# A change to a kernel

A Trainium2 kernel in raw Bass. Each change is traced through the code before it is run; then its result is given, and at the end why.

## The inputs

From the reference program:

~~~python
kernel_name = 'mk_seq_preln_d2_jaxref_r4_8c3e23'
~~~

The reference program's inputs, by name, type and shape:

~~~text
L0_attn_x: float32 [2, 2048, 256]
L0_attn_Wq: float32 [256, 256]
L0_attn_bq: float32 [256]
L0_attn_Wk: float32 [256, 64]
L0_attn_bk: float32 [64]
L0_attn_Wv: float32 [256, 64]
L0_attn_bv: float32 [64]
L0_attn_Wo: float32 [256, 256]
L0_attn_bo: float32 [256]
L0_attn_g1: float32 [256]
L0_attn_b1: float32 [256]
L0_attn_Wf1: float32 [256, 1024]
L0_attn_bf1: float32 [1024]
L0_attn_Wf2: float32 [1024, 256]
L0_attn_bf2: float32 [256]
L0_attn_g2: float32 [256]
L0_attn_b2: float32 [256]
L0_ffn_wqkv: float32 [2, 256, 1536]
L0_ffn_q_scale: float32 [2, 64]
L0_ffn_k_scale: float32 [2, 64]
L0_ffn_wo: float32 [2, 512, 256]
L0_ffn_ln_g: float32 [2, 256]
L0_ffn_ln_b: float32 [2, 256]
L0_ffn_w1: float32 [2, 256, 1364]
L0_ffn_b1: float32 [2, 1364]
L0_ffn_w2: float32 [2, 682, 256]
L0_ffn_b2: float32 [2, 256]
L1_attn_ln_w: float32 [256]
L1_attn_ln_b: float32 [256]
L1_attn_uv_w: float32 [1152, 256]
L1_attn_uv_b: float32 [1152]
L1_attn_gamma: float32 [2, 128]
L1_attn_beta: float32 [2, 128]
L1_attn_w: float32 [255]
L1_attn_o_w: float32 [256, 512]
L1_attn_o_b: float32 [256]
L1_ffn_weight: float32 [256, 256]
L1_ffn_alpha: float32 [1]
L1_ffn_bias: float32 [256]
~~~

## The kernel

This version passes the check below. Parts that the changes do not touch are left out, as marked.

~~~python
import math
from collections import Counter
from contextlib import ExitStack
import numpy as np
import concourse.bass as bass
from concourse import mybir
F32 = mybir.dt.float32
F32R = mybir.dt.float32r
ALU = mybir.AluOpType
ACT = mybir.ActivationFunctionType
AX = mybir.AxisListType
P = 128
D = 256
KC = D // P
# ... lines 15 to 19 left out
A_HEADS, A_KV, A_HD, A_WIN = 16, 4, 16, 64
A_GROUP = A_HEADS // A_KV
A_QK = (A_HEADS + A_KV) * A_HD
# ... lines 23 to 33 left out
def turns(order, steps):
    shifts = [shift for _, _, shift in order]
# ... lines 36 to 42 left out
class Ring:
# ... lines 44 to 48 left out
    def out(self, t, job, cols):
        return self.psum[:, self.banks[self.place[t, job][0]], 0:cols]
# ... lines 51 to 68 left out
    def written(self, t, ins, job):
        ins.then_inc(self.full[self.place[t, job][0]], 1)
    def read(self, t, ins, job):
        ins.then_inc(self.drained[self.place[t, job][0]], 1)
class Slots:
# ... lines 74 to 83 left out
    def out(self, use, cols):
        return self.psum[:, self.place[use][0], 0:cols]
# ... lines 86 to 95 left out
    def written(self, ins, use):
        ins.then_inc(self.full[self.place[use][0]], 1)
    def read(self, ins, use):
        ins.then_inc(self.drained[self.place[use][0]], 1)
# ... lines 100 to 115 left out
def layer_a(nc, io, psum, sem, raw):
# ... lines 117 to 143 left out
    with ExitStack() as ctx:
        def sb(n, shape, dt=F32):
            return ctx.enter_context(nc.sbuf_tensor("a1_" + n, shape, dt))
        ident = sb("ident", [P, P])
# ... lines 148 to 150 left out
        gb = sb("gb", [P, 2, KC])
# ... lines 152 to 174 left out
        x_in = [sb(f"x_in{b}", [P, D]) for b in both]
# ... lines 176 to 220 left out
        jobs.update(turn_f=["f"], up=["u"], down=["y"], setup_a=["sa"], setup_f=["sf"])
        ring = Ring(sem, psum, "a1_ring", range(8), [(t, (job, b)) for name, t, b in turns(order["pe"], NT)
                                                     if name in jobs and (t == 0 or not name.startswith("setup"))
                                                     for job in jobs[name]])
# ... lines 225 to 246 left out
        def _(sp):
            sp.dma_start(gb[:, 0, :], io["a_g1"]).then_inc(gb_in, 16)
            sp.dma_start(gb[:, 1, :], io["a_b1"]).then_inc(gb_in, 16)
            sp.dma_start(ident[:], io["ident"]).then_inc(gb_in, 16)
            def load(t, b):
                if t > 0:
                    sp.wait_ge(xn_ready[b], t)
                sp.dma_start(x_in[b][:], io["x0"][b, t * P:(t + 1) * P, :]).then_inc(x_loaded[b], 16)
            def consts(t, _):
# ... lines 256 to 265 left out
                for k in both:
                    for to in ("Y", "Y1"):
                        sp.dma_start(io[to][k, P - 1:P, :], zero[:]).then_inc(zeroed, 16)
            def load_r(t, _):
# ... lines 270 to 274 left out
                for n, of, at in (("w", "b1_wqkv", 9), ("w1", "b2_w1", 10), ("wo", "b1_wo", 11), ("w2", "b2_w2", 12), ("gb", "b2_gb", 13),
                                  ("b1", "b2_b1", 13)):
                    if t == at:
                        sp.dma_start(raw[n][:], io[of][0]).then_inc(raw_in, 16)
# ... lines 279 to 304 left out
        def _(pool):
# ... lines 306 to 318 left out
            def fill(n):
# ... lines 320 to 322 left out
                out, of = ((line[:, 0:at], w_rev[:, 0:1].broadcast_to([P, at])), (line[:, at:at + C_W], w_rev[:]),
                           (line[:, at + C_W:rest], w_rev[:]),
                           (line[:, rest:], w_rev[:, C_W - 1:C_W].broadcast_to([P, C_LINE - rest])))[n]
                pool.tensor_copy(out, of).then_inc(line_filled, 1)
# ... lines 327 to 331 left out
            def with_bias(t, b):
# ... lines 333 to 336 left out
                pool.tensor_tensor(xh_bo[b][:], xh[b][:], bo[:], ALU.add).then_inc(xb_ready[b], 1)
            def rope_(t, b):
                pool.wait_ge(turned[b], t + 1)
                pool.tensor_tensor(q_cos[b][:], q_cos[b][:], q_sin[b][:], ALU.add).then_inc(rope_ready[b], 1)
# ... lines 341 to 344 left out
            def parts_(t, b):
                pool.wait_ge(rope_ready[b], t + 1)
                ring.wait_last_full(pool, t, ("kT", b))
                rows = q_cos[b][:, A_HEADS * A_HD:].rearrange("p (h d) -> p h d", d=A_HD)
                pool.tensor_copy(parts[b][:, A_HEADS:, 0:2, :].bitcast(F32R),
                                 rows[:, :, None, :].broadcast_to([P, A_KV, 2, A_HD])).then_inc(hi_ready[b], 1)
# ... lines 351 to 353 left out
            def norm_f(t, _):
# ... lines 355 to 361 left out
                pool.tensor_tensor(res[:], res_in[:], b2[:, None, :].broadcast_to([P, BATCH, D]), ALU.add).then_inc(r_own, 1)
                pool.wait_ge(r_own, t + 1)
                pool.tensor_tensor(res[:], res[:], x1[:], ALU.add).then_inc(res_ready, 1)
# ... lines 365 to 370 left out
        def _(act):
# ... lines 372 to 375 left out
            for c in range(KC):
                act.activation(shift_rows[:, c, :], ones[:], ACT.Copy, scale=gb[:, 1, c:c + 1]).then_inc(rows_ready, 1)
            act.wait_ge(wqkv_in, 32)
            for c in range(KC):
                act.activation(w_hi[:, c, :], wqkv[:, c, :], ACT.Copy, scale=gb[:, 0, c:c + 1]).then_inc(w_hi_ready, 1)
# ... lines 381 to 399 left out
            def parts_(t, b):
                act.wait_ge(rope_ready[b], t + 1)
                ring.wait_last_full(act, t, ("qb", b))
                rows = q_cos[b][:, 0:A_HEADS * A_HD].rearrange("p (h d) -> p h d", d=A_HD)
                act.activation(parts[b][:, 0:A_HEADS, 0:4:2, :].bitcast(F32R),
                               rows[:, :, None, :].broadcast_to([P, A_HEADS, 2, A_HD]), ACT.Copy).then_inc(hi_ready[b], 1)
# ... lines 406 to 415 left out
            def exps(t, b, ms):
                for n, m in enumerate(ms):
                    act.wait_ge(top_ready[ms[0]][b], 2 * t + n + 1)
                    for j in range(4):
                        h = 4 * m + j
                        ins = act.activation(probs[b][:, h, :], probs[b][:, h, :], ACT.Exp,
                                             bias=neg_top[b][:, h:h + 1], scale=float(A_HD) ** -0.5)
# ... lines 423 to 461 left out
        def _(dve):
# ... lines 463 to 514 left out
            def rope_(t, b):
# ... lines 516 to 518 left out
                rows = ring.out(t, ("qkv", b), A_QK)
# ... lines 520 to 530 left out
            def parts_(t, b):
                dve.wait_ge(hi_ready[b], 2 * t + 2)
                rows = q_cos[b][:].rearrange("p (h d) -> p h d", d=A_HD)
# ... lines 534 to 572 left out
            def out(t, b):
                ring.wait_full(dve, t, ("wo", b))
                dve.wait_ge(xb_ready[b], t + 1)
                dve.wait_ge(xn_f_ready, t)
                dve.wait_ge(res_ready, t)
                ring.read(t, dve.tensor_tensor(x1[:, b, :], ring.out(t, ("wo", b), D), xh_bo[b][:], ALU.add), ("wo", b))
            def moments_f(t, _):
# ... lines 580 to 587 left out
                dve.tensor_scalar(var_f[:], mv_f[:, :, 1], EPS, None, ALU.add).then_inc(var_f_ready, 1)
# ... lines 589 to 610 left out
            def moments_y(t, _):
# ... lines 612 to 619 left out
                dve.tensor_scalar(var_y[:], mv_y[:, :, 1], EPS, None, ALU.add).then_inc(var_y_ready, 1)
# ... lines 621 to 632 left out
        def _(pe):
# ... lines 634 to 712 left out
            def values(t, b):
                pe.wait_ge(v_moved[b], 16 * t)
                pe.wait_ge(v_shifted[b], 16 * t + 16)
                for n in range(2):
# ... lines 717 to 720 left out
                    for h in range(8 * n, 8 * n + 8):
                        for half, v in ((0, v_back[b]), (1, v_now[b])):
                            rows = slice(A_WIN * half, A_WIN * half + A_WIN)
# ... lines 724 to 734 left out
            def out(t, b):
                if ring.apart(t, ("oT", b), ("wo", b)):
                    ring.wait_drained(pe, t, ("oT", b))
                ring.wait_bank(pe, t, ("wo", b))
                for c in range(KC):
                    ins = pe.matmul(ring.out(t, ("wo", b), D), oT[b][:, c, :], wo[:, c, :], start=(c == 0), stop=(c == KC - 1))
                ring.written(t, ins, ("wo", b))
# ... lines 742 to 776 left out
def layer_b(nc, io, psum, sem, raw, early):
# ... lines 778 to 819 left out
    with ExitStack() as ctx:
        def sb(n, shape, dt=F32):
            return ctx.enter_context(nc.sbuf_tensor(f"{name}_sb_{n}", shape, dt))
# ... lines 823 to 826 left out
        def over(n, at, shape):
            return nc.alloc_sbuf_tensor_at(f"{name}_{n}", shape, F32, offset=at)
        ident, ident_place = early["ident"], sb("ident", [P, P])
# ... lines 830 to 846 left out
        w_raw0, wo_raw0, w1_raw0, w2_raw0, gb, b1_raw = (raw[n] for n in ("w", "wo", "w1", "w2", "gb", "b1"))
# ... lines 848 to 893 left out
        jobs.update(turn_f=["f"], up=["w"], down=["y"], bias=["bias"])
        ring = Ring(sem, psum, f"{name}_ring", range(8), [(t, (job, b)) for stage, t, b in turns(order["pe"], steps)
                                                          if stage in jobs and (stage != "bias" or t == 0)
                                                          for job in jobs[stage]])
# ... lines 898 to 916 left out
        def tile_rows(a, t, b, cols=slice(0, D), back=0):
            at = (t % NT + 1) * P - back
            return a[b, at:at + P, cols]
        with ExitStack() as prepare:
# ... lines 921 to 930 left out
            def _(sp):
                for b in both:
                    sp.dma_start(h_in[b][:, 0:P], tile_rows(io["Y"], 0, b, slice(0, P))).then_inc(h_loaded[b], 16)
                    sp.dma_start(h_in[b][:, P:D], tile_rows(io["Y"], 0, b, slice(P, D), 1)).then_inc(h_loaded[b], 16)
# ... lines 935 to 943 left out
            def _(act):
# ... lines 945 to 947 left out
                for c in range(KC):
                    act.activation(w1_hi[:, c, :], w1_raw0[:, c, :], ACT.Copy, scale=gb[:, 0, c:c + 1]).then_inc(raw_hi, 1)
# ... lines 950 to 952 left out
            def _(dve):
# ... lines 954 to 968 left out
                dve.tensor_tensor(b1[:, 0, :], psum[:, 0, 0:n_in], b1_raw[:], ALU.add).then_inc(bias_done, 1)
# ... lines 970 to 978 left out
        def next_part(n):
            if n < 3:
                col = (1, 0, 2)[n]
# ... lines 982 to 985 left out
        def _(sp):
# ... lines 987 to 996 left out
            def residual(t, b):
                ring.wait_last_drained(sp, t, ("wo", b))
                if t >= NT:
                    sp.wait_ge(y2_stored[b], 16 * (t - NT + 1))
                sp.dma_start(res[b][:], tile_rows(io["Y"], t, b)).then_inc(res_loaded[b], 16)
            def load_f(t, b):
# ... lines 1003 to 1013 left out
                sp.dma_start(x_f[:, b, 0:P], tile_rows(io["Y1"], t, b, slice(0, P))).then_inc(f_loaded[b], 16)
                sp.dma_start(x_f[:, b, P:D], tile_rows(io["Y1"], t, b, slice(P, D), 1)).then_inc(f_loaded[b], 16)
# ... lines 1016 to 1028 left out
            def out(t, b):
                ring.wait_drained(sp, t, ("wo", b))
                sp.dma_start(tile_rows(io["Y1"], t, b), y1[b][:]).then_inc(stored[b], 16)
# ... lines 1032 to 1034 left out
            def swap(t, n):
                if t == NT:
                    raw, job = next_part(n)[0], (("k", 1), ("q", 1), ("v", 1), ("wo", 0), ("y", 1))[n]
                    col = (1, 0, 2)[n] if n < 3 else 0
# ... lines 1039 to 1043 left out
            def swap_f(t, m):
                if t == NT:
                    cols = slice(2 * m * P, (2 * m + 2) * P)
                    ring.wait_full(sp, t - 1, ("w", m))
                    sp.dma_start(w1_next[:, :, cols], io["b2_w1"][1][:, :, cols]).then_inc(next_f_in[m], 16)
# ... lines 1049 to 1057 left out
        def _(pool):
            pool.wait_ge(consts_ready, 9)
            def rope_(t, _):
                pool.wait_ge(rope_loaded, 16 * t + 16)
                for b in both:
                    for of in turned:
                        pool.wait_ge(of[b], t)
# ... lines 1065 to 1073 left out
            def project_k(t, b):
# ... lines 1075 to 1080 left out
                pool.tensor_tensor(k, k, qk_sin[b][:, 1, :, :], ALU.add).then_inc(sum_qk[b], 1)
# ... lines 1082 to 1084 left out
            def project_q(t, b):
                pool.wait_ge(turned[0][b], t + 1)
                q = qk_cos[b][:, 0, :, :]
                pool.tensor_tensor(q, q, qk_sin[b][:, 0, :, :], ALU.add).then_inc(qk_ready[b], 1)
# ... lines 1089 to 1107 left out
        def _(act):
            act.wait_ge(consts_ready, 9)
            def load(t, b):
# ... lines 1111 to 1115 left out
                act.dma_start(h_in[b][:, 0:P], tile_rows(io["Y"], t, b, slice(0, P))).then_inc(h_loaded[b], 16)
                act.dma_start(h_in[b][:, P:D], tile_rows(io["Y"], t, b, slice(P, D), 1)).then_inc(h_loaded[b], 16)
# ... lines 1118 to 1191 left out
            def swap_f(t, m):
                if t == NT:
                    act.wait_ge(next_f_in[m], 16)
                    cols = slice(2 * m * P, (2 * m + 2) * P)
# ... lines 1196 to 1202 left out
        def _(dve):
# ... lines 1204 to 1281 left out
            def out(t, b):
                ring.wait_full(dve, t, ("wo", b))
                dve.wait_ge(res_loaded[b], 16 * t + 16)
                dve.wait_ge(stored[b], 16 * t)
                ring.read(t, dve.tensor_tensor(y1[b][:], ring.out(t, ("wo", b), D), res[b][:], ALU.add), ("wo", b))
            def moments(t, _):
# ... lines 1288 to 1294 left out
                dve.tensor_scalar(var[:], mv[:, :, 1], EPS, None, ALU.add).then_inc(var_ready, 1)
# ... lines 1296 to 1323 left out
            def bias(t, _):
                if t == 0:
                    ring.wait_full(dve, t, ("bias", 0))
                    ring.read(t, dve.tensor_tensor(b1[:, 1, :], ring.out(t, ("bias", 0), n_in), b1[:, 1, :], ALU.add), ("bias", 0))
                    ring.wait_drained(dve, t, ("bias", 0))
                    dve.sem_inc(early_done, 1)
            def swap_f(t, m):
                if t == NT:
                    cols = slice(2 * m * P, (2 * m + 2) * P)
# ... lines 1333 to 1343 left out
        def _(pe):
            pe.wait_ge(consts_ready, 9)
            def bias(t, _):
                if t == 0:
                    pe.wait_ge(early_in, 16)
                    ring.wait_bank(pe, t, ("bias", 0))
# ... lines 1350 to 1433 left out
            def turn_o(t, b):
# ... lines 1435 to 1438 left out
                for c in range(pairs):
                    ins = pe.transpose(ring.out(t, ("oT", b), 512)[:, c * P:(c + 1) * P], o_n[b][:, c * P:(c + 1) * P], ident[:])
                ring.written(t, ins, ("oT", b))
            def out(t, b):
                if ring.apart(t, ("oT", b), ("wo", b)):
                    ring.wait_drained(pe, t, ("oT", b))
                if t == NT:
                    pe.wait_ge(next_lo, 4)
                ring.wait_bank(pe, t, ("wo", b))
                for c in range(pairs):
                    ins = product3(pe, ring.out(t, ("wo", b), D), oT_hi[b][:, c, :], oT_lo[b][:, c, :], wo_hi[:, c, :],
                                   wo_lo[:, c, :], c == 0, c == pairs - 1)
                ring.written(t, ins, ("wo", b))
            def turn_f(t, _):
                pe.wait_ge(xn_ready, t + 1)
                ring.wait_bank(pe, t, ("f", 0))
                for c in range(KC):
                    for b in both:
                        ins = pe.transpose(ring.out(t, ("f", 0), 512)[:, c * 256 + b * P:c * 256 + (b + 1) * P],
                                           xn[:, b, c * P:(c + 1) * P], ident[:])
                ring.written(t, ins, ("f", 0))
            def up(t, m):
# ... lines 1461 to 1469 left out
                ring.written(t, ins, ("w", m))
            def down(t, b):
# ... lines 1472 to 1474 left out
                tok = slice(b * P, (b + 1) * P)
# ... lines 1476 to 1480 left out
                ring.written(t, ins, ("y", b))
            in_turns(order["pe"], steps, {"bias": bias, "turn_h": turn_h, "project_k": project_k, "project_q": project_q,
                                      "project_v": project_v, "turn_qk": turn_qk, "scores": scores, "scores2": scores2,
                                      "turn_p": turn_p, "turn_p2": turn_p2, "values": values, "turn_o": turn_o, "out": out,
                                      "turn_f": turn_f, "up": up, "down": down})
# ... lines 1486 to 1498 stand in the diff
    LAG, AHEAD, RING = 3, 3, 3
    last_chunk = LAG + (C_CHUNKS - 1) * NT // 2
    first_slot, last_slot = -4, LAG + C_TILES // 2
    narrow, outputs = (0, 1, 2, 7), (3, 4, 5, 6)
    def step_in(slot):
        for b, begin in enumerate((0, last_chunk)):
            if 0 <= slot - begin < C_STEPS:
                return [C_STEPS * b + slot - begin]
        return []
# ... lines 1508 to 1510 left out
    def pe_order():
        for slot in range(first_slot, last_slot):
            for n in range(2):
# ... lines 1514 to 1516 left out
                if n == 1:
                    for step in step_in(slot + 1):
                        yield "turn_h", step
                        if step == 0:
                            yield "shifts", 0
# ... lines 1522 to 1526 left out
                if n == 0:
                    for step in step_in(slot):
                        yield "base", step
                        yield "u", (step, 0)
                        yield "u", (step, 1)
            for step in step_in(slot):
# ... lines 1533 to 1538 left out
    def bank_uses():
        slot_banks = tuple(range(8))
        for stage, at in pe_order():
            if stage == "scores":
                slot_banks = narrow
            if stage == "values":
                if at % NT == 0:
                    for e in range(C_EC):
                        yield ("o", (at // NT, e)), outputs
            elif stage == "shifts":
                yield ("shifts", 0), slot_banks
                yield ("shifts", 1), slot_banks
            else:
                yield (stage, at), slot_banks
    with ExitStack() as ctx:
        def sb(n, shape, dt=F32):
            return ctx.enter_context(nc.sbuf_tensor(f"c1_{n}", shape, dt))
        def over(n, at, shape, dt=F32):
            return nc.alloc_sbuf_tensor_at(f"c1_{n}", shape, dt, offset=at)
        def here():
            return -(-nc.sbuf_base // 32) * 32
        ident, ident_place = early["ident"], sb("ident", [P, P])
        late_at, late = here(), sb("late", [P, 8 * D + 8 * D])
        early_place = sb("early", [P, 4 * D + 8])
        v_lo_at, v_lo = here(), sb("v_lo", [P, NT, C_E], F32R)
        kern_at, kern_lo = here(), [sb(f"kern_lo{n}", [P, C_CHUNK], F32R) for n in range(RING)]
        v_hi = sb("v_hi", [P, NT, C_E], F32R)
        qk_hi, qk_lo = sb("qk_hi", [P, 2, SEQ], F32R), sb("qk_lo", [P, 2, SEQ], F32R)
        w_hi, w_lo = sb("w_hi", [P, KC, C_PROJ], F32R), sb("w_lo", [P, KC, C_PROJ], F32R)
# ... lines 1568 to 1574 stand in the diff
        x2 = [sb(f"x2{k}", [P, 2, D]) for k in range(2)]
        xn = sb("xn", [P, 2, D])
        r_out = [sb(f"r_out{k}", [P, 2, D]) for k in range(2)]
        rope = sb("rope", [P, 2, C_STEP])
        stats, mv, var, rstd = sb("stats", [P, 2, 6]), sb("mv", [P, 2, 2]), sb("var", [P, 2, 2]), sb("rstd", [P, 2, 2])
        hT_hi = [sb(f"hT_hi{k}", [P, KC, C_STEP], F32R) for k in range(2)]
        hT_lo = [sb(f"hT_lo{k}", [P, KC, C_STEP], F32R) for k in range(2)]
        base = sb("base", [P, 2, C_STEP])
        turned = sb("turned", [P, 2, 2, C_STEP])
        u_out = sb("u_out", [P, C_EC, C_STEP])
        y_stats, y_mv, y_var, y_rstd = sb("y_stats", [P, 4, 6]), sb("y_mv", [P, 4, 2]), sb("y_var", [P, 4]), sb("y_rstd", [P, 4])
        kern_hi = [sb(f"kern_hi{n}", [P, C_CHUNK], F32R) for n in range(RING)]
        v_act = over("v_act", v_lo_at, [P, NT, C_E])
        kern = [over(f"kern{n}", kern_at + 4 * n * C_CHUNK, [P, C_CHUNK]) for n in range(RING)]
        u_in, yT_hi = over("u_in", late_at, [P, C_EC, C_CHUNK]), over("yT_hi", late_at, [P, KC, C_CHUNK], F32R)
        yT_lo = over("yT_lo", late_at + 4096, [P, KC, C_CHUNK], F32R)
        x3, x_out = over("x3", late_at + 8192, [P, 4, D]), over("x_out", late_at + 12288, [P, 4, D])
        b_v_raw = over("b_v_raw", late_at + 10240, [P, C_E])
# ... lines 1593 to 1599 stand in the diff
             "consts_ready", "x_loaded", "summed", "var_ready", "rstd_ready", "xn_ready", "h_hi_ready", "rope_in", "rotated",
             "turned_ready", "q_hi_ready", "q_lo_ready", "v_lo_ready", "r_ready", "u_stored", "scaled", "pool_own"))
        r_stored = [sem(f"c1_r_stored{k}") for k in range(2)]
        (row_in, later_in, rows_ready, w_hi_ready, w_ready, b_ready, bias_in, dve_setup) = (
            sem(f"c1_{n}") for n in ("row_in", "later_in", "rows_ready", "w_hi_ready", "w_ready", "b_ready",
# ... lines 1605 to 1610 left out
        def step_rows(a, n, pad=0):
            at = pad + n % C_STEPS * C_STEP
            return a[n // C_STEPS][at:at + C_STEP, :].rearrange("(w p) d -> p w d", p=P)
# ... lines 1614 to 1619 left out
        def step_cols(n):
            return slice(n % C_STEPS * C_STEP, (n % C_STEPS + 1) * C_STEP)
        @block.sync
        def _(sp):
            def load(n):
                if n > 0:
                    sp.wait_ge(summed, n)
                    sp.dma_start(x_in[:], step_rows(io["X"], n)).then_inc(x_loaded, 16)
                    sp.dma_start(y_in[:], step_rows(io["Y"], n, P)).then_inc(x_loaded, 16)
                if n == 0:
                    sp.dma_start(rope[:], io["c_rope"][:, 0, :, :]).then_inc(rope_in, 16)
                    for dst, src in ((b_raw[:], io["c_b_col"]), (b_v_raw[:], io["c_b_v"].partition_broadcast(P)),
                                     (gamma[:], io["c_gamma"]), (beta[:], io["c_beta"]),
                                     (o_b[:], io["c_o_b"].partition_broadcast(P))):
                        sp.dma_start(dst, src).then_inc(row_in, 16)
                if n == 2:
                    toeplitz = bass.AP(tensor=io["LINE"].tensor, offset=P - 1, ap=[[C_LINE - 1, P], [1, C_SPAN]])
                    sp.dma_start(bias[:, 0:C_SPAN], toeplitz).then_inc(bias_in, 16)
            def u(n):
                ring.wait_drained(sp, ("u", (n, 0)))
                ring.wait_drained(sp, ("u", (n, 1)))
                sp.dma_start(io["U"][n // C_STEPS][:, :, step_cols(n)], u_out[:]).then_inc(u_stored, 16)
            def next_rope(n):
                if n + 1 < BATCH * C_STEPS:
                    sp.wait_ge(rotated, n + 1)
                    sp.dma_start(rope[:], io["c_rope"][:, (n + 1) % C_STEPS, :, :]).then_inc(rope_in, 16)
            def residual(n):
                sp.wait_ge(r_ready, n + 1)
                sp.dma_start(step_rows(io["R"], n), r_out[n % 2][:]).then_inc(r_stored[n % 2], 16)
            def steps_of(g):
                return C_STEPS * (g // C_CHUNKS) + C_CHUNK // C_STEP * (g % C_CHUNKS + 1)
# ... lines 1651 to 1662 left out
                    ring.wait_full(sp, ("turn_y", (g - 1, 1)))
                sp.dma_start(x3[:], chunk_rows(io["R"], g)).then_inc(r_in_done, 16)
            def store(g):
                for n in range(2):
# ... lines 1667 to 1679 stand in the diff
                        if i % NT == 11:
                            load_r(i // NT)
                        if i % NT == 12:
                            load_u(i // NT)
# ... lines 1684 to 1690 left out
        def _(pool):
# ... lines 1692 to 1698 left out
            def sum_(n):
# ... lines 1700 to 1704 left out
                pool.tensor_tensor(x2[n % 2][:], x_in[:], y_in[:], ALU.add).then_inc(summed, 1)
# ... lines 1706 to 1708 left out
            def residual(n):
                pool.wait_ge(xn_ready, n + 1)
                if n == 0:
                    pool.wait_ge(row_in, 80)
                r = r_out[n % 2]
                pool.tensor_tensor(r[:], x2[n % 2][:], r[:], ALU.add).then_inc(pool_own, 1)
                pool.wait_ge(pool_own, n + 1)
                pool.tensor_tensor(r[:], r[:], o_b[:, None, :].broadcast_to([P, 2, D]), ALU.add).then_inc(r_ready, 1)
            def base_(n):
                pool.wait_ge(rotated, n + 1)
                pool.tensor_tensor(turned[:, :, 0, :], turned[:, :, 0, :], turned[:, :, 1, :], ALU.add).then_inc(turned_ready, 1)
# ... lines 1720 to 1723 left out
            def add_bias(g):
# ... lines 1725 to 1727 left out
                pool.tensor_tensor(x_out[:], x3[:], d_bias[:, None, :].broadcast_to([P, 4, D]), ALU.add).then_inc(biased, 1)
# ... lines 1729 to 1738 left out
            for slot in range(first_slot, last_slot):
                tile(tile_in(slot, 0) + AHEAD - 1)
                for n in step_in(slot):
                    base_(n)
                for n in step_in(slot + 2):
                    moments(n)
                for n in step_in(slot + 1):
                    residual(n)
                for n in step_in(slot + 3):
# ... lines 1748 to 1752 left out
        def _(act):
            for dst, src in ((d_w[:], io["d_w"]), (alpha[:], io["d_alpha"].partition_broadcast(P)),
# ... lines 1755 to 1757 left out
            for c in range(KC):
                act.activation(shift_rows[:, c, :], ones[:], ACT.Copy, scale=gb[:, 1, c:c + 1]).then_inc(rows_ready, 1)
            for c in range(KC):
                act.activation(w_hi[:, c, :], w_raw[:, c, :], ACT.Copy, scale=gb[:, 0, c:c + 1]).then_inc(w_hi_ready, 1)
# ... lines 1762 to 1765 left out
                act.activation(hT_hi[n % 2][:], ring.out(("turn_h", n), 512).rearrange("p (c q) -> p c q", c=KC), ACT.Copy)\
                   .then_inc(h_hi_ready, 1)
            def base_(n):
                if n == 0:
# ... lines 1770 to 1778 stand in the diff
                    act.wait_ge(q_lo_ready, n)
                for k in range(2):
                    for a in range(2):
                        ins = act.activation(turned[:, k, a, :], base[:, a, :], ACT.Identity, bias=beta[:, k, a:a + 1],
                                             scale=gamma[:, k, a:a + 1])
                ins.then_inc(scaled, 1)
            def u(n, m):
                if n > 0 and m == 0:
                    act.wait_ge(u_stored, 16 * n)
                ring.wait_full(act, ("u", (n, m)))
                for k in (2 * m, 2 * m + 1):
                    ins = act.activation(u_out[:, k, :], ring.out(("u", (n, m)), 512)[:, (k % 2) * C_STEP:(k % 2 + 1) * C_STEP],
                                         ACT.Silu, bias=b_col[:, k:k + 1])
                ring.read(ins, ("u", (n, m)))
            def v(n, w):
# ... lines 1794 to 1796 left out
                act.activation(v_act[:, 2 * (n % C_STEPS) + w, :], ring.out(("v", (n, w)), C_E), ACT.Silu)
                ring.read(act.activation(v_hi[:, 2 * (n % C_STEPS) + w, :], ring.out(("v", (n, w)), C_E), ACT.Silu), ("v", (n, w)))
# ... lines 1799 to 1815 left out
            for slot in range(first_slot, last_slot):
                for n in step_in(slot - 1):
                    v(n, 1)
                tile(tile_in(slot, 0) + AHEAD - 1)
                for n in step_in(slot):
# ... lines 1821 to 1824 left out
                for n in step_in(slot + 1):
                    turn_h(n)
                for n in step_in(slot):
# ... lines 1828 to 1832 left out
        def _(dve):
            own = Links(dve, dve_own)
            dve.wait_ge(consts_ready, 5)
            def moments(n):
# ... lines 1837 to 1843 left out
                dve.tensor_scalar(var[:, :, 0], mv[:, :, 1], EPS, None, ALU.add)
                dve.tensor_scalar(var[:, :, 1], mv[:, :, 1], 1.0 + EPS, EPS * EPS, ALU.mult, ALU.add).then_inc(var_ready, 1)
# ... lines 1846 to 1853 left out
                        ins = dve.tensor_scalar(out[:, w, :], x2[n % 2][:, w, :], mv[:, w, 0:1], rstd[:, w, k:k + 1],
                                                ALU.subtract, ALU.mult)
                ins.then_inc(xn_ready, 1)
            def weights():
                for c in range(KC):
# ... lines 1859 to 1868 stand in the diff
                dve.sem_inc(b_ready, 2)
                dve.tensor_copy(b_rows[:], b_v_raw[:]).then_inc(b_ready, 1)
                dve.wait_ge(b_ready, 3)
                dve.tensor_tensor(b_rows[32:64, :], b_v_raw[32:64, :], b_rows[32:64, :].bitcast(F32), ALU.subtract).then_inc(b_ready, 1)
            def signs():
                setup = Links(dve, dve_setup)
                dve.wait_ge(later_in, 64)
                setup.link(dve.tensor_reduce(total[:], d_w[:], AX.XY, ALU.add, apply_absolute_value=True))
# ... lines 1877 to 1881 left out
                setup.link(dve.tensor_scalar(above[:], d_w[:], delta[:, 0:1], None, ALU.is_gt))
                setup.link(dve.tensor_scalar(below[:], d_w[:], delta[:, 1:2], None, ALU.is_lt))
# ... lines 1884 to 1903 left out
            def kern_of(i):
# ... lines 1905 to 1910 left out
                ring.read(dve.scalar_tensor_tensor(out=kern[i % RING][:], in0=ring.out(("scores", i), C_CHUNK),
                                                   scalar=float(C_S) ** -0.5, in1=bias[:, at:at + C_CHUNK],
                                                   op0=ALU.mult, op1=ALU.add), ("scores", i))
# ... lines 1914 to 1922 left out
            def add_residual(g, n):
                dve.wait_ge(r_in_done, 16 * g + 16)
                ring.wait_full(dve, ("project", (g, n)))
                ring.read(dve.tensor_tensor(x3[:, 2 * n:2 * n + 2, :],
                                            ring.out(("project", (g, n)), 2 * D).rearrange("p (w d) -> p w d", w=2),
                                            x3[:, 2 * n:2 * n + 2, :], ALU.add), ("project", (g, n)))
                ring.wait_drained(dve, ("project", (g, n)))
                dve.sem_inc(x3_ready, 1)
            def y_moments(g, _):
# ... lines 1932 to 1937 left out
                dve.tensor_scalar(y_var[:], y_mv[:, :, 1], EPS, None, ALU.add).then_inc(y_var_ready, 1)
# ... lines 1939 to 1948 left out
            def out(g, n):
                ring.wait_full(dve, ("ternary", (g, n)))
                ring.read(dve.scalar_tensor_tensor(
                    out=x_out[:, 2 * n:2 * n + 2, :], in0=ring.out(("ternary", (g, n)), 2 * D).rearrange("p (w d) -> p w d", w=2),
                    scalar=alpha[:, 0:1], in1=x_out[:, 2 * n:2 * n + 2, :], op0=ALU.mult, op1=ALU.add), ("ternary", (g, n)))
# ... lines 1954 to 1963 left out
            for slot in range(first_slot, last_slot):
                tile(tile_in(slot, 0) + AHEAD - 1)
                for n in step_in(slot - 1):
                    v_parts(n, 0)
                    v_parts(n, 1)
                for n in step_in(slot + 1):
# ... lines 1970 to 1972 left out
                for n in step_in(slot):
                    base_(n)
                for n in step_in(slot + 2):
                    moments(n)
# ... lines 1977 to 1982 stand in the diff
                        signs()
            end = C_TILES // NT - 1
            for stage, n in [(gate, 0), (add_residual, 0), (add_residual, 1), (y_moments, 0), (y_norm, 0), (turn_y, 0),
                             (turn_y, 1), (out, 0), (out, 1)]:
                stage(end, *([] if stage is gate else [n]))
        @block.tensor
        def _(pe):
            pe.wait_ge(consts_ready, 5)
# ... lines 1991 to 1999 stand in the diff
                for c in range(KC):
                    ins = pe.matmul(ring.out(("shifts", 1), C_E), shift_rows[:, c, :], w_raw[:, c, C_E:2 * C_E],
                                    start=(c == 0), stop=(c == KC - 1))
                ring.written(ins, ("shifts", 1))
            def total_(_):
                pe.wait_ge(dve_setup, 1)
                ring.wait_bank(pe, ("total", 0))
                ring.written(pe.matmul(ring.out(("total", 0), 1), ones[:], total[:], start=True, stop=True), ("total", 0))
            def turn_h(n):
                pe.wait_ge(xn_ready, n + 1)
                ring.wait_bank(pe, ("turn_h", n))
                for c in range(KC):
                    for w in range(2):
                        ins = pe.transpose(ring.out(("turn_h", n), 512)[:, c * C_STEP + w * P:c * C_STEP + (w + 1) * P],
                                           xn[:, w, c * P:(c + 1) * P], ident[:])
                ring.written(ins, ("turn_h", n))
            def columns(n, job, part, col):
                for c in range(KC):
                    ins = product3(pe, ring.out(job, 512)[:, part * C_STEP:(part + 1) * C_STEP], w_hi[:, c, col:col + P],
                                   w_lo[:, c, col:col + P], hT_hi[n % 2][:, c, :], hT_lo[n % 2][:, c, :], c == 0, c == KC - 1)
                return ins
            def base_(n):
                ring.wait_drained(pe, ("turn_h", n))
# ... lines 2023 to 2031 stand in the diff
                for k in (2 * m, 2 * m + 1):
                    ins = columns(n, ("u", at), k % 2, k * P)
                ring.written(ins, ("u", at))
            def v(at):
# ... lines 2036 to 2039 left out
                tok = slice(w * P, (w + 1) * P)
                pe.matmul(ring.out(("v", at), C_E), e0[:], b_rows[:], start=True, stop=False)
                for c in range(KC):
                    ins = product3(pe, ring.out(("v", at), C_E), hT_hi[n % 2][:, c, tok], hT_lo[n % 2][:, c, tok],
                                   w_hi[:, c, C_E:2 * C_E], w_lo[:, c, C_E:2 * C_E], False, c == KC - 1)
                ring.written(ins, ("v", at))
            def scores(i):
                g, j = i // NT, i % NT
                row, t = g // C_CHUNKS, g % C_CHUNKS
                if i < NT or j == 0:
                    pe.wait_ge(q_lo_ready, C_STEPS * row + max(C_CHUNK // C_STEP * (t + 1), j // 2 + 1))
# ... lines 2051 to 2053 left out
                keys = slice(j * P, (j + 1) * P)
                queries = slice(t * C_CHUNK, (t + 1) * C_CHUNK)
                ins = product3(pe, ring.out(("scores", i), C_CHUNK), qk_hi[:, 1, keys], qk_lo[:, 1, keys],
                               qk_hi[:, 0, queries], qk_lo[:, 0, queries], True, True)
                ring.written(ins, ("scores", i))
            def values(i):
# ... lines 2060 to 2063 left out
                for e in range(C_EC):
                    if j == 0:
                        ring.wait_bank(pe, ("o", (g, e)))
                    cols = slice(e * P, (e + 1) * P)
                    ins = product3(pe, ring.out(("o", (g, e)), C_CHUNK), v_hi[:, j, cols], v_lo[:, j, cols],
                                   kern_hi[i % RING][:], kern_lo[i % RING][:], j == 0, j == NT - 1)
                    if j == NT - 1:
                        ring.written(ins, ("o", (g, e)))
                if j < NT - 1:
                    ins.then_inc(pv_done, 1)
                else:
                    ring.wait_full(pe, ("o", (g, C_EC - 1)))
                    pe.sem_inc(pv_done, 1)
            def project(at):
                g, n = at
                ring.wait_bank(pe, ("project", at))
                for w in range(2):
                    for e in range(C_EC):
# ... lines 2082 to 2111 left out
def tables():
# ... lines 2113 to 2139 left out
    rope = np.stack([np.concatenate([np.cos(ang)] * 2), np.concatenate([-np.sin(ang), np.sin(ang)])], 1).astype(f)
    rope = rope.reshape(P, 2, C_STEPS, C_STEP).transpose(0, 2, 1, 3)
    c["c_rope"] = np.ascontiguousarray(np.concatenate([rope, rope[:, :1]], 1))
    return c
SCRATCH = {"X": (BATCH, SEQ, D), "Y": (BATCH, P + SEQ, D), "Y1": (BATCH, P + SEQ, D),
           "LINE": (P, C_LINE), "U": (BATCH, P, C_EC, SEQ), "R": (BATCH, SEQ, D)}
def build(nc, arrays):
# ... lines 2147 to 2150 left out
    with ExitStack() as ctx:
        psum = ctx.enter_context(nc.psum_tensor("psum", [P, 8, BANK], F32))
        early = placed(nc, "c1", -(-nc.sbuf_base // 32) * 32, C_EARLY)
# ... lines 2154 to 2160 left out
def rows(w):
    n, m = w.shape[-2:]
    return np.ascontiguousarray(np.swapaxes(w.reshape(w.shape[:-2] + (n // P, P, m)), -3, -2))
def cols(v):
    return np.ascontiguousarray(np.swapaxes(v.reshape(v.shape[:-1] + (-1, P)), -2, -1))
def swapped(a):
    half = a.shape[-1] // 2
    return np.concatenate([a[..., half:], a[..., :half]], -1)
# ... lines 2169 to 2171 left out
def gates_and_values(w):
    pad = np.zeros(w.shape[:-1] + (B_FC * P - B_HID,), w.dtype)
    a, g = (np.concatenate([part, pad], -1).reshape(w.shape[:-1] + (B_FC, P)) for part in (w[..., :B_HID], w[..., B_HID:]))
    return np.stack([g, a], -2).reshape(w.shape[:-1] + (2 * B_FC * P,))
def layout(i):
    a, f, c, d = ({k[len(p):]: v for k, v in i.items() if k.startswith(p)} for p in (
        "L0_attn_", "L0_ffn_", "L1_attn_", "L1_ffn_"))
    uv_w, uv_b = c["uv_w"].T, c["uv_b"]
    w2_pad = np.zeros((B_LAYERS, B_FC * P - B_HID, D), np.float32)
    arrays = {
        "x0": a["x"],
        "a_wqkv": rows(np.concatenate([paired(a["Wq"]), paired(a["Wk"]), a["Wv"]], 1)),
        "a_bqkv": np.concatenate([paired(a["bq"]), paired(a["bk"]), a["bv"]]),
        "a_wo": rows(a["Wo"]), "a_bo": a["bo"], "a_g1": cols(a["g1"]), "a_b1": cols(a["b1"]),
        "a2_w1": rows(a["Wf1"]), "a2_w2": rows(a["Wf2"]), "a2_b1": cols(a["bf1"]), "a2_b2": a["bf2"].reshape(1, D),
        "a2_gb": np.stack([cols(a["g2"]), cols(a["b2"])], 1),
        "b1_wqkv": rows(f["wqkv"]), "b1_wo": rows(f["wo"]),
        "b1_scale": np.concatenate([f["q_scale"], f["k_scale"], swapped(f["q_scale"]), swapped(f["k_scale"])], -1),
# ... lines 2190 to 2197 stand in the diff
        "c_gb": np.stack([cols(c["ln_w"]), cols(c["ln_b"])], 1),
        "c_o_b": c["o_b"], "c_w_rev": c["w"][::-1].reshape(1, C_W), "c_wo": rows(c["o_w"].T),
        "d_w": rows(d["weight"].T), "d_alpha": d["alpha"], "d_bias": d["bias"],
    }
# ... lines 2202 to 2211 left out
~~~

## The check

Each version is built for the chip and then run in the instruction-level simulator with its race detector on. The run must end, and the outputs must be finite and agree with the reference within bounds. A version can fail by a data race, a semaphore race, a deadlock, NaN or inf, wrong values, a read of memory that it has not written, or a refusal by the build. The simulator fills memory that was never written with NaN and refuses most reads of bytes that still belong to an earlier tile.

## Change 1, to the kernel above

~~~diff
--- before.py
+++ after.py
@@ -1486,13 +1486,14 @@
 C_E, C_S = 512, 128
 C_EC = C_E // P
 C_W = 2 * P - 1
-C_PROJ = 2 * C_E + 2 * C_S
+C_PROJ = 2 * C_E + C_S
+HALF = C_S // 2
 C_STEP = 2 * P
 C_STEPS = SEQ // C_STEP
 C_CHUNK = 512
 C_CHUNKS = SEQ // C_CHUNK
 C_TILES = BATCH * C_CHUNKS * NT
-C_EARLY = {"ident": (P,), "w_raw": (KC, C_PROJ), "b_v_raw": (C_E,), "d_w": (KC, D), "rows": (2 * D,), "x_in": (2, D), "y_in": (2, D), "gb": (2, KC)}
+C_EARLY = {"ident": (P,), "w_raw": (KC, C_PROJ), "b_v_raw": (C_E,), "d_w": (KC, D), "rows": (2 * D + KC * C_S,), "x_in": (2, D), "y_in": (2, D), "gb": (2, KC)}
 C_LINE = 2 * SEQ
 C_SPAN = (SEQ - P) + (SEQ - C_CHUNK) + C_CHUNK
 def layer_c(nc, io, psum, sem, early):
@@ -1568,7 +1569,7 @@
         b_rows, e0 = sb("b_rows", [P, C_E], F32R), sb("e0", [P, P], F32R)
         bias = sb("bias", [P, C_LINE])
         o_b, wo = sb("o_b", [P, D]), sb("wo", [P, C_EC, D])
-        gamma, beta, b_col = sb("gamma", [P, 2, 2]), sb("beta", [P, 2, 2]), sb("b_col", [P, C_EC + 2])
+        gamma, beta, b_col = sb("gamma", [P, 2, 2]), sb("beta", [P, 2, 2]), sb("b_col", [P, C_EC + 1])
         w_sign, d_bias, alpha = sb("w_sign", [P, KC, D], F32R), sb("d_bias", [P, D]), sb("alpha", [P, 1])
         power = sb("power", [P, 4])
         x_in, y_in, gb, w_raw = (early[n] for n in ("x_in", "y_in", "gb", "w_raw"))
@@ -1593,7 +1594,7 @@
         d_w, above, below = (over(n, late_at + at, [P, KC, D]) for n, at in (("d_w", 12288), ("above", 0), ("below", 2048)))
         shift_rows = over("shift_rows", late_at + 15360, [P, KC, P])
         ones, total, delta = over("ones", kern_at, [P, P]), over("total", kern_at + 512, [P, 1]), over("delta", kern_at + 544, [P, 2])
-        b_raw = over("b_raw", kern_at + 608, [P, C_EC + 2])
+        b_raw = over("b_raw", kern_at + 608, [P, C_EC + 1])
         ring = Slots(sem, psum, "c_ring", list(bank_uses()))
         (consts_ready, x_loaded, summed, var_ready, rstd_ready, xn_ready, h_hi_ready, rope_in, rotated, turned_ready, q_hi_ready,
          q_lo_ready, v_lo_ready, r_ready, u_stored, scaled, pool_own) = (sem(f"c1_{n}") for n in (
@@ -1667,13 +1668,13 @@
                     ring.wait_drained(sp, ("ternary", (g, n)))
                 sp.dma_start(chunk_rows(io["out"], g), x_out[:]).then_inc(stored, 16)
             for slot in range(first_slot, last_slot):
+                for n in step_in(slot):
+                    next_rope(n)
+                    u(n)
+                for n in step_in(slot + 1):
+                    residual(n)
                 for n in step_in(slot + 4):
                     load(n)
-                for n in step_in(slot + 1):
-                    residual(n)
-                for n in step_in(slot):
-                    u(n)
-                    next_rope(n)
                 for k in range(2):
                     i = tile_in(slot, k)
                     if 0 <= i < C_TILES:
@@ -1770,9 +1771,9 @@
                     act.wait_ge(b_ready, 3)
                     act.wait_ge(row_in, 80)
                 ring.wait_full(act, ("base", n))
-                for k in range(2):
-                    ins = act.activation(base[:, k, :], ring.out(("base", n), 512)[:, k * C_STEP:(k + 1) * C_STEP], ACT.Silu,
-                                         bias=b_col[:, C_EC + k:C_EC + k + 1])
+                act.activation(base[:, 0, :], ring.out(("base", n), C_STEP), ACT.Silu, bias=b_col[:, C_EC:C_EC + 1])
+                for to, of in ((slice(0, HALF), slice(HALF, C_S)), (slice(HALF, C_S), slice(0, HALF))):
+                    ins = act.activation(base[to, 1, :], ring.out(("base", n), C_STEP)[of, :], ACT.Silu, bias=b_col[of, C_EC:C_EC + 1])
                 ring.read(ins, ("base", n))
                 ring.wait_drained(act, ("base", n))
                 if n > 0:
@@ -1859,10 +1860,11 @@
                     dve.wait_ge(w_hi_ready, c + 1)
                     dve.scalar_tensor_tensor(out=w_lo[:, c, :], in0=w_raw[:, c, :], scalar=gb[:, 0, c:c + 1],
                                              in1=w_hi[:, c, :].bitcast(F32), op0=ALU.mult, op1=ALU.subtract).then_inc(w_ready, 1)
+            def shifts():
                 dve.wait_ge(row_in, 80)
                 ring.wait_full(dve, ("shifts", 0))
                 ring.wait_full(dve, ("shifts", 1))
-                ring.read(dve.tensor_tensor(b_col[:], ring.out(("shifts", 0), C_EC + 2), b_raw[:], ALU.add), ("shifts", 0))
+                ring.read(dve.tensor_tensor(b_col[:], ring.out(("shifts", 0), C_EC + 1), b_raw[:], ALU.add), ("shifts", 0))
                 ring.read(dve.tensor_tensor(b_v_raw[:], ring.out(("shifts", 1), C_E), b_v_raw[:], ALU.add), ("shifts", 1))
                 ring.wait_drained(dve, ("shifts", 0))
                 ring.wait_drained(dve, ("shifts", 1))
@@ -1977,6 +1979,8 @@
                 tile(tile_in(slot, 1) + AHEAD - 1)
                 for n in step_in(slot + 1):
                     turn_h(n)
+                    if n == 0:
+                        shifts()
                 for n in step_in(slot):
                     qk(n)
                     if n == 1:
@@ -1991,9 +1995,9 @@
             def shifts(_):
                 pe.wait_ge(rows_ready, KC)
                 ring.wait_bank(pe, ("shifts", 0))
-                for n, col in enumerate(list(range(0, C_E, P)) + [2 * C_E, 2 * C_E + P]):
+                for n, col in enumerate(list(range(0, C_E, P)) + [2 * C_E]):
                     for c in range(KC):
-                        ins = pe.matmul(ring.out(("shifts", 0), C_EC + 2)[:, n:n + 1], w_raw[:, c, col:col + P], gb[:, 1, c:c + 1],
+                        ins = pe.matmul(ring.out(("shifts", 0), C_EC + 1)[:, n:n + 1], w_raw[:, c, col:col + P], gb[:, 1, c:c + 1],
                                         start=(c == 0), stop=(c == KC - 1))
                 ring.written(ins, ("shifts", 0))
                 ring.wait_bank(pe, ("shifts", 1))
@@ -2023,9 +2027,7 @@
                 if n == 0:
                     pe.wait_ge(w_ready, KC)
                 ring.wait_bank(pe, ("base", n))
-                for k in range(2):
-                    ins = columns(n, ("base", n), k, 2 * C_E + k * P)
-                ring.written(ins, ("base", n))
+                ring.written(columns(n, ("base", n), 0, 2 * C_E), ("base", n))
             def u(at):
                 n, m = at
                 ring.wait_bank(pe, ("u", at))
@@ -2190,8 +2192,8 @@
         "b2_w1": rows(gates_and_values(f["w1"])), "b2_b1": cols(gates_and_values(f["b1"])),
         "b2_w2": rows(np.concatenate([f["w2"], w2_pad], 1)), "b2_b2": f["b2"],
         "b2_gb": np.stack([cols(f["ln_g"]), cols(f["ln_b"])], 2),
-        "c_w": rows(np.concatenate([uv_w, swapped(uv_w[:, 2 * C_E:])], 1)),
-        "c_b_col": cols(np.concatenate([uv_b[:C_E], uv_b[2 * C_E:], swapped(uv_b[2 * C_E:])])),
+        "c_w": rows(uv_w),
+        "c_b_col": cols(np.concatenate([uv_b[:C_E], uv_b[2 * C_E:]])),
         "c_b_v": uv_b[C_E:2 * C_E],
         "c_gamma": np.stack([c["gamma"], swapped(c["gamma"])], 1).transpose(2, 0, 1),
         "c_beta": np.stack([c["beta"], swapped(c["beta"])], 1).transpose(2, 0, 1),
~~~

### Trace

1. Hunks in order.
 - Constants: `C_PROJ` 1280 to 1152, new `HALF` = 64, and the `rows` entry of `C_EARLY` grows from 512 to 768 elements.
 - `b_col` and `b_raw`: 6 columns to 5.
 - sync engine: the slot body becomes `next_rope`, `u`, `residual`, `load`. It was `load`, `residual`, `u`, `next_rope`.
 - act `base_`: the second half of `base` is now made by two 64-partition activations that swap halves.
 - dve: the tail of `weights` becomes `shifts()`, called after `turn_h(0)`.
 - PE `shifts`: 5 column groups. PE `base_`: one 256-column product.
 - Host: `c_w` and `c_b_col` lose their swapped copies.

2. Do the early places still match the overlays? After `ident`, the old sum is 2560 + 512 + 512 + 512 = 4096 elements. The new sum is 2304 + 512 + 512 + 768 = 4096, which is exactly `late`'s 16·D. Thus `x_in`, `y_in` and `gb` keep their places over `early_place` (512 + 512 + 4 padded to 8 = 1032 = 4D+8). `w_raw` now covers late bytes 0 to 9216.

3. The early entries `b_v_raw` and `d_w` now sit at 9216 and 11264, while the overlays stay at 10240 and 12288. Could a reader meet the wrong one? Layer C takes only `ident`, `x_in`, `y_in`, `gb` and `w_raw` from `early`. It fills its own `b_v_raw` by `(b_v_raw[:], io["c_b_v"]...)` on sync and its own `d_w` on act. The ranges 0–9216, 10240–12288, 12288–14336 and `shift_rows` at 15360–16384 are disjoint. The early loads are left out, so only the names used in layer C can be checked.

4. Shapes. `uv_w` holds 512 + 512 + 128 = 1152 columns, so `rows(uv_w)` is [128, 2, 1152] and equals `w_raw`. `c_b_col` has 640 values, so `cols` gives [128, 5] and equals `b_raw`. `w_hi` and `w_lo` use `C_PROJ`. The highest column read is 2·C_E + P = 1152, which is in bounds. `b_raw` takes bytes 608–628 of the kern area, clear of `delta` at 544–552.

5. PE `shifts`: columns 0, 128, 256, 384 and 1024 go to n = 0..4, each with two matmuls, `start` at c = 0. A later group's start clears the bits of the bank, but each earlier group in that bank is complete by then and its data stay. The dve reads `C_EC + 1` = 5 columns, all written. Column 4 is the bias of the shared projection, read as `C_EC:C_EC + 1`.

6. PE `base_`: `columns(n, ("base", n), 0, 2 * C_E)` writes columns 0–255 of the bank with the start at c = 0 and the stop at c = 1. `written` is on the last matmul. Act reads `C_STEP` = 256 columns, so nothing unwritten is read.

7. Are the split activations legal? Input PSUM partitions 64–127 and bias `b_col[64:128]` go to SBUF partitions 0–63; the other one is the mirror. Input and bias start together, starts are 0 and 64 with 64 partitions each, and the output is fp32 in SBUF. ScalarE may read PSUM and take a [P,1] bias. The Trainium skill does not state a rule that an activation's output must start on its input's partition; partitions come from dim 0 of each operand, and each operand here has its own plain dim 0. This is the least familiar operand form in the diff.

8. Values: `swapped` puts the upper half first. Old `base[0:64,1]` was Silu of projection columns 64–127 plus their bias. New `base[0:64,1]` is Silu of PSUM partitions 64–127 plus `b_col[64:128]`, the same numbers; the mirror covers 64–127. `gamma[:, :, 1]` and the sine table stay in the swapped layout, which suits it.

9. Does the single increment cover three activations? `ring.read(ins, ...)` sits on the third. The ScalarE queue is strict FIFO by the Trainium skill's tensor-engine page, and `ring.wait_drained(act, ("base", n))` then holds the `turned` activations. The PSUM reads of the first two stand ahead of the increment on that same queue, so PE's reuse of the bank follows them.

10. dve `shifts()`: who fills the waits? PE order at slot -1, n = 1 is `turn_h` 0, then `shifts` 0. PE `turn_h(0)` waits `xn_ready` 1; PE `shifts` waits `rows_ready` 2 from act. The dve at slot -1 runs `turn_h(0)`, whose inputs come from PE `turn_h` and act's high part, then `shifts()`. No edge leads back from PE `shifts` to dve `shifts()`, since its banks are among the first uses. `row_in` 80 is five DMAs from sync's `load(0)` at slot -4. No cycle.

11. Consumers of the moved work: act `base_(0)` at slot 0 waits `b_ready` 3, reached by `sem_inc(b_ready, 2)` and the copy, both after `wait_drained` of the two shift jobs. The remaining increment brings 4 after the `b_rows` subtraction; PE `v`'s wait is left out, but the counts are unchanged. `w_ready` 2 still comes from `weights`, whose call is left out.

12. `signs()` writes `above` and `below` over late bytes 0–4096, where `w_raw` lies. Has PE finished reading `w_raw`? `signs()` runs with qk n = 1, slot 1, while `shifts()` at slot -1 has waited for both shift banks to be full; `weights` waited for act's `w_hi_ready`. The order survives the move. `kern` buffers over `ones` and `b_raw` begin only with tile 0, later than slot -1.

13. Sync reorder, hang question. At slot s sync waits `rotated` s+1, drained u(s), `r_ready` s+2, then `summed` s+4 for `load(s+4)`. Slots -4 to -2 have no step for the first three groups, so loads 0 to 2 go as before. Slot -1: `residual(0)`, then `load(3)`. Slot 0: `next_rope(0)`, `u(0)`, `residual(1)`, `load(4)`. The visible slot-s work on pool is base s, moments s+2, residual s+1, then a stage for s+3; dve has moments s+2. All those rest on loads up to s+3, issued at sync slot s-1. Nothing visible of slot s needs load s+4.

14. Could the earlier `next_rope` stop `u`? `rotated` n+1 comes from dve `base_(n)` after act `scaled`. Act's u(n,0) waits for `u_stored` 16·n from the previous step and for PE's full bank, so no loop forms. Rope is overwritten only after `rotated`, whose wait moved with it. At the second batch's start the same offsets repeat, and `load` still precedes the tile-driven `load_r` and `load_u`. `residual` keeps its `r_ready` wait and separate semaphores by parity.

15. Weighing: layout, counts, values and orders close. The riskiest new access is the half-swapping activation from PSUM 64–127 to SBUF 0–63; its order is closed by `ring.wait_drained(act, ("base", n))` and its operands by the matching `of` slices. The second risk is sync's later `load`, closed by its four-slot lead. The forecast is a pass.

Verdict before the run: it passes the check (chance of passing: 86 in 100).

### Result

The version passed the check. It also gave the right result on a Trainium2 chip.

## Why change 1 passed

A near version failed with a data race:

~~~text
RaceCondition: Single-core race (core 0)
WRITE(c1_shift_rows_37886) without proper synchronization with prior op READ(c1_x_in_54) which is Pool instruction #683, but this WRITE is only synchronized with Pool instructions through #682.
Prior Instruction I-38146 :  PL TensorTensor wait:S[c1_consts_ready]>=5 out=[dt.float32@c1_x20_set:[[512, 128], [1, 512]]] in=[dt.float32@c1_x_in_54_set:[[512, 128], [1, 512]], dt.float32@c1_y_in_55_set:[[512, 128], [1, 512]]] op=AluOpType.add  update:S[c1_summed]++1
[cut]
~~~

From that version to this one:

~~~diff
--- before.py
+++ after.py
@@ -1494,5 +1494,5 @@
 C_CHUNKS = SEQ // C_CHUNK
 C_TILES = BATCH * C_CHUNKS * NT
-C_EARLY = {"ident": (P,), "w_raw": (KC, C_PROJ), "b_v_raw": (C_E,), "d_w": (KC, D), "rows": (2 * D,), "x_in": (2, D), "y_in": (2, D), "gb": (2, KC)}
+C_EARLY = {"ident": (P,), "w_raw": (KC, C_PROJ), "b_v_raw": (C_E,), "d_w": (KC, D), "rows": (2 * D + KC * C_S,), "x_in": (2, D), "y_in": (2, D), "gb": (2, KC)}
 C_LINE = 2 * SEQ
 C_SPAN = (SEQ - P) + (SEQ - C_CHUNK) + C_CHUNK
~~~

The easiest thing to break is the packing of early buffers. Cutting `C_PROJ` from 1280 to 1152 shrinks `w_raw` by 2·128 = 256 elements, and every early buffer listed after it moves down. `x_in` must lie past `late`, because `shift_rows` is laid over late bytes 15360–16384.

The line that keeps this right is the longer `C_EARLY` entry, `"rows": (2 * D + KC * C_S,)`, with 768 elements. After `ident`, 2304 + 512 + 512 + 768 = 4096 elements, so `x_in` starts at byte 16384, the end of `late`.

In the near version `rows` had 512 elements. The sum was 3840 and `x_in` began at byte 15360, exactly on `shift_rows`. The message names that pair: a write of `c1_shift_rows_37886` against the Pool TensorTensor I-38146, which reads `c1_x_in_54` and increments `c1_summed`. The writer is likely act's `act.activation(shift_rows[:, c, :], ...)`. No ordering with that Pool read was needed while the bytes were apart. The rule comes from the message: a write over bytes that an earlier instruction of another engine reads must be synchronized with that read.

The trace in hindsight. The forecast was right. Steps 2 and 3 decided it: the sum of 4096 elements, and `shift_rows` at 15360–16384 below `x_in`. Step 15 says the later `load` is "closed by its four-slot lead". By step 13's own count, work of slot s needs loads up to s+3, issued at slot s-1, so the lead that matters is one slot. Step 15 also ranks the half-swapping activation as riskiest, while the near version broke in the packing.

The result settles step 7's open doubt for this case: the activations from partitions 64–127 to 0–63 and back gave the right result on the chip too. Steps 10, 11, 13 and 14 leaned partly on left-out stage bodies; the pass shows no deadlock or race there.

To carry over. When a size change shrinks one entry of a packed buffer list, recompute the byte start of every later entry and compare it with the buffers placed at fixed offsets, since these do not move along.
